# A change to a kernel

A Trainium2 kernel in raw Bass. Each change is traced through the code before it is run; then its result is given, and at the end why.

## The inputs

From the reference program:

~~~python
kernel_name = 'mk_vit_tower_postln_d1_tok_img256_r4_55465c'
~~~

The reference program's inputs, by name, type and shape:

~~~text
x: float32 [4, 1, 1024, 64]
L0_tok_d_gamma_batched: float32 [1024, 1024]
L0_tok_Wq: float32 [64, 64]
L0_tok_bq: float32 [64]
L0_tok_Wk: float32 [64, 64]
L0_tok_bk: float32 [64]
L0_tok_Wv: float32 [64, 64]
L0_tok_bv: float32 [64]
L0_tok_Wo: float32 [64, 64]
L0_tok_bo: float32 [64]
L0_tok_prelu_a: float32 []
L0_attn_W_in: float32 [64, 256]
L0_attn_b_in: float32 [256]
L0_attn_W_conv: float32 [128, 128]
L0_attn_b_conv: float32 [128]
L0_attn_A_log: float32 [128, 16]
L0_attn_W_bc: float32 [128, 32]
L0_attn_b_bc: float32 [32]
L0_attn_W_dt: float32 [128, 128]
L0_attn_b_dt: float32 [128]
L0_attn_W_out: float32 [128, 64]
L0_attn_b_out: float32 [64]
L0_ffn_route_id: int32 [64]
L0_ffn_Wi: float32 [128, 64]
L0_ffn_bi: float32 [128]
L0_ffn_Wr: float32 [2, 16, 128, 128]
L0_ffn_br: float32 [2, 16, 128]
L0_ffn_Ws: float32 [2, 1, 128, 128]
L0_ffn_bs: float32 [2, 1, 128]
L0_ffn_Wo: float32 [64, 128]
L0_ffn_bo: float32 [64]
~~~

## The kernel

This version passes the check below. Parts that the changes do not touch are left out, as marked.

~~~python
from collections import namedtuple
from contextlib import ExitStack
import concourse.bass as bass
from concourse import mybir
F32 = mybir.dt.float32
BF16 = mybir.dt.bfloat16
I32 = mybir.dt.int32
ALU = mybir.AluOpType
ACT = mybir.ActivationFunctionType
AX = mybir.AxisListType
P = 128
IMAGES = 4
# ... lines 13 to 16 left out
HID = 128
EXPERTS = 16
LAYERS = 2
HALF = T // 2
TILES = T // P
GROUPS = 64
# ... lines 23 to 73 left out
    16: (USE_L2,), 17: (USE_L2 + 1,), 19: (USE_OUT2,), 21: (USE_VAR2,), 24: (USE_ROWS,),
}
BESIDE_Y = 2
BESIDE_ACT = {
    7: (USE_OUT1,), 9: (USE_VAR1,), 12: (USE_F0, USE_F0 + 1), 14: (USE_L1,), 15: (USE_L1 + 1,), 16: (USE_L2,),
    17: (USE_L2 + 1,), 19: (USE_OUT2,), 21: (USE_VAR2,), 24: (USE_ROWS,),
}
BESIDE_DVE = {5: (USE_YT,), 6: (USE_YT + 1,), 11: (USE_VAR1,), 23: (USE_VAR2,)}
BESIDE_STORE = 13
HALF_PE = {21: "y", 23: "out1", 25: "var1", 27: "f", 29: "layer1"}
HALF_ACT = {19: "y", 23: "square1", 25: "log1", 27: "f", 29: "layer1"}
HALF_DVE = {22: "y", 26: "var1"}
FULL_Y, FULL_OUT1, FULL_VAR1, FULL_F, FULL_L1, FULL_L2, FULL_OUT2, FULL_VAR2, FULL_ROWS = 1, 3, 4, 5, 7, 9, 11, 12, 13
F_YG, F_IN, F_L1, F_L2 = 1, 2, 3, 4
WARM_STEPS = (*range(2, 13), 19)
BIAS_ROWS = 96
BIAS_STEPS = 6
# ... lines 91 to 106 stand in the diff
            return ctx.enter_context(nc.sbuf_tensor(name, shape, dt))
        def ps(name, shape):
            return ctx.enter_context(nc.psum_tensor(name, shape, F32))
        def sem(name):
            return ctx.enter_context(nc.semaphore(name))
        pack = sb("pack", [P, PACK_COLS])
        gam = sb("gam", [P, TILES, T])
        expert_w = sb("expert_w", [P, LAYERS, EXPERTS + 1, HID])
        group_w = sb("group_w", [P, GROUPS_IMG, LAYERS, HID])
        wvo = sb("wvo", [P, D])
        w_mc = sb("w_mc", [P, INNER])
        b_mc = sb("b_mc", [P, 1])
        neg_a = sb("neg_a", [P, STATES])
        neg_ba = sb("neg_ba", [P, 2])
        route_i = sb("route_i", [BIAS_ROWS, GROUPS], I32)
        route_f = sb("route_f", [BIAS_ROWS, GROUPS])
        route_eq = sb("route_eq", [BIAS_ROWS, GROUPS])
        onehot = sb("onehot", [BIAS_ROWS, GROUPS], BF16)
        bias_w = sb("bias_w", [BIAS_ROWS, LAYERS * HID], BF16)
        route_ok = sb("route_ok", [1, 2, GROUPS])
        route_x = sb("route_x", [1, GROUPS], I32)
# ... lines 128 to 149 left out
        ln_x = sb("ln_x", [P, HALF])
# ... lines 151 to 154 left out
        f = sb("f", [P, T])
        yg = f
        late_w = gam[:, 4:8, :].rearrange("p a (g l h) -> p (a g) l h", l=LAYERS, h=HID)
        spare = gam[:, 1:4, :].rearrange("p a t -> p (a t)")
        half_f = [spare[:, g * HALF:(g + 1) * HALF] for g in range(2)]
        half_x, half_q, half_h1, half_y = ([spare[:, T + (2 * i + g) * HALF // 2:T + (2 * i + g + 1) * HALF // 2]
                                            for g in range(2)] for i in range(4))
        half_res = [gam[:, 0, HALF + g * HALF // 2:HALF + (g + 1) * HALF // 2] for g in range(2)]
        acc_y = ps("acc_y", [P, T])
        slot = ps("decay", [P, T])
        work = ps("work", [P, T])
        acc_r = ps("acc_r", [P, HALF])
        tail = ps("tail", [P, HALF])
        bc_dram = nc.dram_tensor("bc_dram", (IMAGES, 2 * STATES, T), F32, kind="Internal").ap()
        def const(name, rows=P, row0=0):
            at, cols = PACK_AT[name]
            return pack[row0:row0 + rows, at:at + cols]
# ... lines 172 to 177 stand in the diff
        s_rw = sem("expert_weights_loaded")
        s_ones = sem("ones_row_set")
        s_wvo = sem("folded_weights_ready")
        s_mc0 = sem("warm_up_weights_zeroed")
        s_ea = sem("exp_a_ready")
        s_na = sem("neg_a_ready")
        s_neg = sem("negative_bias_and_slope_ready")
        s_rt = sem("route_steps")
        s_ri = sem("route_or_none_ready")
        s_ws = sem("shared_weights_ready")
        s_cw = sem("combined_weights_ready")
        s_gw = [sem(f"group_weights_loaded_{g}") for g in range(2)]
        work_full = sem("work_full")
        work_read = sem("work_read")
        tail_full = sem("tail_full")
        tail_read = sem("tail_read")
        carry_saved = sem("carry_saved")
# ... lines 195 to 226 left out
        s_bias = sem("biases_split")
# ... lines 228 to 353 left out
        def _(sp):
# ... lines 355 to 362 left out
            sp.dma_start(expert_w[:, :, 0:EXPERTS, :], routed_w).then_inc(s_rw, 16)
# ... lines 364 to 367 left out
            def rows(k, row0):
                b, n = k // STEPS, k % STEPS
                if b not in SPLIT:
                    return bc_dram[b, row0 + n, :].partition_broadcast(P)
                first, s = HALF * (n // TILES), 2 * (n % TILES)
                return bc_dram[b, row0 + s:row0 + s + 2, first:first + HALF].partition_broadcast(P)
# ... lines 374 to 391 left out
            def look_up_group(b, g):
                chosen[g] = sp.value_load(route_x[0:1, GROUPS_IMG * b + g:GROUPS_IMG * b + g + 1],
                                          min_val=0, max_val=EXPERTS)
# ... lines 395 to 420 left out
            for p in PHASES:
                for n in range(STEPS):
# ... lines 423 to 441 left out
                    if 0 <= p < ALONE and 4 <= n < 12:
                        if p == 0 and n == 4:
                            sp.wait_ge(s_rt, 6)
# ... lines 445 to 463 left out
        def _(pe):
# ... lines 465 to 539 left out
            def first_from_xc(g):
                pe.wait_ge(first_xc, g + 1)
                if g == 0:
                    pe.wait_ge(s_pack2, 16)
# ... lines 544 to 550 left out
            def centred_weights():
                pe.wait_ge(first_bc_read, 1)
                pe.wait_ge(s_pack2, 16)
                centre64 = const("centre", D)[:, 0:D]
                nc.tensor.matmul(acc_r[:, 128:192], const("w_out_t", D), centre64, start=True, stop=True)
                nc.tensor.matmul(acc_r[:, 192:256], const("w_o_t", D), centre64, start=True, stop=True)
                nc.tensor.matmul(acc_r[:, 256:257], const("centre"), const("b_out"), start=True, stop=True)
                nc.tensor.matmul(acc_r[:, 257:258], const("centre"), const("b_o"), start=True, stop=True)\
# ... lines 559 to 620 left out
            def first_gate_product():
                pe.wait_ge(delta_ready, 2)
                for i, bank in enumerate((tail, acc_r)):
                    nc.tensor.matmul(bank[:, :], const("w_gate")[D * i:D * i + D, :], hT[D * i:D * i + D, 0, :],
                                     start=True, stop=True).then_inc(first_gate, 1)
# ... lines 626 to 644 left out
            def states_out(q):
# ... lines 646 to 652 left out
                for c in range(job.halves * TILES // 2):
                    at, to = job.at % 6 * HALF + c * P, job.first + c * P
                    mm = nc.tensor.matmul(acc_y[:, to:to + P], hc[:, at:at + P], ident,
# ... lines 656 to 662 left out
            def residual(b, use):
                begin_tail(b, use)
                source = hT[:, b % 2, :] if use == USE_OUT1 else h1T[:, :]
                nc.tensor.matmul(tail_at(b, use)[0], const("centre"), source, start=True, stop=False,
# ... lines 667 to 673 left out
            def fill_tail(b, use, part):
# ... lines 675 to 682 left out
                if use in (USE_YT, USE_YT + 1):
                    i = use - USE_YT
                    pe.wait_ge(y_read, b + 1)
                    for c in range(4 * i, 4 * i + 4):
                        mm = nc.tensor.transpose(bank[:, (c % 4) * P:(c % 4 + 1) * P], y_t[:, c * P:(c + 1) * P],
                                                 ident)
# ... lines 689 to 696 left out
                elif use in (USE_VAR1, USE_VAR2):
                    pe.wait_ge(ln_sq, 2 * b + (1 if use == USE_VAR1 else 2))
                    mm = nc.tensor.matmul(bank[:, :], const("average"), ln_q[:, :], start=True, stop=True)
# ... lines 700 to 704 left out
                elif use in (USE_L1, USE_L1 + 1, USE_L2, USE_L2 + 1):
                    layer, i = (use - USE_L1) // 2, (use - USE_L1) % 2
                    if b == 0 and use == USE_L1:
                        pe.wait_ge(s_bias, BIAS_STEPS)
                        pe.wait_ge(s_rt, 3)
# ... lines 710 to 712 left out
                    nc.tensor.matmul(bank[:, :].rearrange("p (g t) -> p g t", t=GROUP),
                                     bias_w[:, layer * HID:(layer + 1) * HID],
                                     onehot[:, first:first + 8].unsqueeze(2).broadcast_to([BIAS_ROWS, 8, GROUP]),
# ... lines 716 to 720 left out
                elif use == USE_ROWS:
                    pe.wait_ge(ln_out, 2 * b + 2)
                    for c in range(TILES // 2):
                        mm = nc.tensor.transpose(bank[:, c * P:(c + 1) * P], ln_y[:, c * P:(c + 1) * P], ident)
                mm.then_inc(tail_filled(b, use)[0], 1)
            def half_residual(g, bank):
# ... lines 727 to 730 left out
                for i in range(2):
                    nc.tensor.matmul(bank[D * i:D * i + D, chunk(0)], const("centre", D, D * g)[:, D * g:D * g + D],
                                     hT[D * g:D * g + D, ALONE % 2, chunk(i)], start=True, stop=False,
                                     skip_group_check=True)
            def half_layer(g, layer, i, bank, columns):
# ... lines 736 to 739 left out
                nc.tensor.matmul(bank[:, columns].rearrange("p (g t) -> p g t", t=GROUP),
                                 bias_w[:, layer * HID:(layer + 1) * HID],
                                 onehot[:, first:first + 4].unsqueeze(2).broadcast_to([BIAS_ROWS, 4, GROUP]),
                                 start=True, stop=False, skip_group_check=True)
                for e in range(4):
                    at = columns.start + e * GROUP
# ... lines 746 to 749 left out
            def half_tail(g, part):
                bank_a, bank_b, bank_c = half_banks(g)
                full = half_full[g]
                if part == "y":
# ... lines 754 to 758 left out
                    for i, bank in enumerate((bank_a, bank_b)):
                        pe.wait_ge(half_y_read[g], 1 + i)
                        for c in range(TILES // 4):
                            at = g * HALF + i * HALF // 2 + c * P
                            mm = nc.tensor.transpose(bank[:, c * P:(c + 1) * P], y_t[:, at:at + P], ident)
# ... lines 764 to 770 left out
                if part == "var1":
                    pe.wait_ge(half_sq[g], 1)
                    nc.tensor.matmul(bank_a[:, chunk(0)], const("average"), half_q[g], start=True, stop=True)\
# ... lines 774 to 779 left out
                if part == "layer1":
                    half_layer(g, 0, 0, bank_a, chunk(0))
                    half_layer(g, 0, 1, bank_b, chunk(0))
                    nc.tensor.matmul(bank_c[:, chunk(0)], const("centre"), half_h1[g], start=True, stop=False,
# ... lines 784 to 794 left out
                if part == "var2":
                    pe.wait_ge(half_sq[g], 2)
                    nc.tensor.matmul(bank_b[:, chunk(0)], const("average"), half_q[g], start=True, stop=True)\
                        .then_inc(full, 1)
                if part == "rows":
                    pe.wait_ge(half_out[g], 2)
                    for c in range(TILES // 4):
                        mm = nc.tensor.transpose(bank_a[:, c * P:(c + 1) * P], half_y[g][:, c * P:(c + 1) * P], ident)
                    mm.then_inc(full, 1)
            first_head()
            for p in range(IMAGES):
                for n in range(STEPS):
# ... lines 807 to 820 left out
                    for i, (start, end) in enumerate(parts(p, n)):
# ... lines 822 to 825 left out
                                pe.wait_ge(half_y_read[0], 2)
                            keep_warm(acc_y, 1)
                        if p == 0 and n >= 5 and n != 9:
                            if (n, i) == (5, 0):
                                pe.wait_ge(delta_ready, 2)
                            if (n, i) == (10, 0):
                                pe.wait_ge(first_gate_read, 2)
                            keep_warm(tail, 1)
                        for q in ended(start - 4, end - 4):
                            states_out(q)
                        if p == ALONE:
                            for use in BESIDE_PE.get(2 * n + i, ()):
                                fill_tail(BESIDE, use, WHOLE)
                            if 2 * n + i in HALF_PE:
                                if HALF_PE[2 * n + i] == "y":
                                    half_residual(0, half_banks(0)[2])
# ... lines 842 to 847 stand in the diff
                        first_convolution(1)
                    if p == 0 and n == 2:
                        first_from_xc(1)
                    if following is not None and n in SIDE_AT:
                        side_projection(head, SIDE_AT[n])
                    if following is not None and n == STEPS - 1:
                        scores(following, 0)
                    if p != ALONE:
                        for b, m in last_steps(p, n, 0):
# ... lines 857 to 864 stand in the diff
                half_residual(1, half_banks(1)[2])
                for q in ended(TOTAL - 2, TOTAL):
                    states_out(q)
                keep_warm(acc_y, 1)
                half_tail(1, "y")
                half_tail(1, "out1")
                half_tail(0, "layer2a")
                half_tail(1, "var1")
                half_tail(0, "layer2b")
                half_tail(1, "f")
                half_tail(0, "out2")
                half_tail(1, "layer1")
                half_tail(0, "var2")
                half_tail(1, "layer2")
                half_tail(0, "rows")
                half_tail(1, "out2")
                keep_warm(acc_y, 1)
                half_tail(1, "var2")
                keep_warm(acc_y, 3)
                half_tail(1, "rows")
            end_of_program()
# ... lines 886 to 894 stand in the diff
            nc.scalar.activation(neg_ba[:, :], pack[:, at:at + 2], ACT.Copy, scale=-1.0).then_inc(s_neg, 1)
            def decay_exp(q, target, columns):
                job = JOBS[q]
                if job.state == 0 and job.image == 0:
                    act.wait_ge(delta_ready, 2 if job.first else 1)
                    act.wait_ge(s_na, 1)
                elif job.state == 0 and job.first == 0:
                    act.wait_ge(delta_ready, 2 * job.image + 2)
                op = nc.scalar.activation(target, delta[:, job.image % 2, columns], ACT.Exp,
                                          scale=neg_a[:, job.state:job.state + 1])
                op.then_inc(decay_ready, (columns.stop - columns.start) // HALF)
            def own_decay(q):
                made, halves = vector_made(q), JOBS[q].halves
                if made >= 2:
                    act.wait_ge(scan_done, end_of(job_with(vector_made, VECTOR_JOBS, made + halves - 3)))
                decay_exp(q, decay_own[:, two_banks(made, halves)], tokens(q))
            def fill_slot(q):
# ... lines 912 to 915 left out
                for at, halves in ((job.at, 1), (job.at + 1, 1)) if in_halves else ((job.at, job.halves),):
# ... lines 917 to 919 left out
                    columns = slice(first, first + halves * HALF)
                    if on_vector(q):
                        nc.scalar.activation(slot[:, two_banks(at, halves)], u[:, job.image % 2, columns], ACT.Copy)\
                            .then_inc(u_copied, halves)
                    else:
                        decay_exp(q, slot[:, two_banks(at, halves)], columns)
# ... lines 926 to 974 left out
            def first_head():
# ... lines 976 to 978 left out
                act.wait_ge(s_pack2, 16)
# ... lines 980 to 1000 left out
                    .then_inc(prelu_part, 1)
            def convolution(b):
                for i in range(2):
                    at = slice(i * HALF, (i + 1) * HALF)
                    act.wait_ge(work_full, conv_use(b) + i + 1)
                    nc.scalar.activation(xc[:, at], work[:, at], ACT.Silu, bias=b_mc[:, :]).then_inc(work_read, 1)
            def first_gates():
                for i, bank in enumerate((tail, acc_r)):
                    act.wait_ge(first_gate, i + 1)
                    nc.scalar.activation(quarters(gate[:, 0, :])[:, i, :, :], bank[:, :].rearrange("p (g t) -> p g t", g=2),
                                         ACT.Silu, bias=const("b_gate")).then_inc(first_gate_read, 1)
            def gates(b):
                pair, full, read, before = gate_at(b)
                if b >= 2:
                    act.wait_ge(*tail_taken(b - 2, USE_YT + 1))
                for i in range(2):
# ... lines 1017 to 1027 stand in the diff
                    nc.scalar.activation(work[:, at], work[:, at], ACT.Relu, bias=const("b_dt")).then_inc(sp_step, 1)
            def softplus_curve(b):
                act.wait_ge(sp_step, 6 * b - 2)
                nc.scalar.activation(delta[:, b % 2, :], delta[:, b % 2, :], ACT.Exp, scale=-1.0).then_inc(sp_step, 1)
                act.wait_ge(sp_step, 6 * b - 1)
                nc.scalar.activation(delta[:, b % 2, :], delta[:, b % 2, :], ACT.Ln, bias=1.0).then_inc(sp_step, 1)
            def y_out(b):
                act.wait_ge(hc_used, 2 * STEPS * (b + 1))
                nc.scalar.activation(y_t[:, :], acc_y[:, :], ACT.Copy).then_inc(y_read, 1)
            def last_part(b, n):
                if n == 1:
                    y_out(b)
                if n in ACT_TAIL:
                    take_tail(b, ACT_TAIL[n])
            def take_tail(b, use):
                bank = tail_at(b, use)[0]
                if use in (USE_OUT1, USE_OUT2):
# ... lines 1045 to 1050 left out
                    nc.scalar.activation(ln_x[:, :], bank[:, :], ACT.Identity, bias=bias)\
# ... lines 1052 to 1078 left out
            def half_tail(g, part):
                bank_a, bank_b, bank_c = half_banks(g)
                full = half_full[g]
                if part == "y":
# ... lines 1083 to 1085 left out
                    for i in range(2):
                        columns = slice(g * HALF + i * HALF // 2, g * HALF + (i + 1) * HALF // 2)
                        nc.scalar.activation(y_t[:, columns], acc_y[:, columns], ACT.Copy).then_inc(half_y_read[g], 1)
# ... lines 1089 to 1112 left out
                if part in ("layer1", "layer2", "layer2a", "layer2b"):
                    second = part != "layer1"
                    for i, bank in enumerate((bank_a, bank_b)):
                        if i == 1 if g or part == "layer2b" else part == "layer1" or i == 0:
                            act.wait_ge(full, (FULL_L2 if second else FULL_L1) + i)
                            nc.scalar.activation(half_f[g][:, chunk(i)], bank[:, chunk(second)], ACT.Relu)\
                                .then_inc(half_f_ready[g][i], 1)
                if part == "rows":
                    act.wait_ge(full, FULL_ROWS)
                    nc.scalar.activation(half_res[g], bank_a[:, chunk(0)], ACT.Copy).then_inc(half_rows[g], 1)
            first_head()
            for p in PHASES:
                for n in range(STEPS):
                    head, following, k = step_of(p, n)
                    if head is not None and head > 1 and n == 9:
                        convolution(head)
                    for i, (start, end) in enumerate(parts(p, n)):
# ... lines 1130 to 1142 stand in the diff
                                prelu_parts(head)
                            if head > 1 and n == 9:
                                gates(head)
# ... lines 1146 to 1153 stand in the diff
                            next_evictions((0, 1, 2))
                        if p == 0 and (n, i) == (1, 0):
                            next_evictions((3,))
                        if p == 0 and (n, i) == (2, 0):
                            act.preload_act_table_set("silu_and_others")
                            first_silu(1)
                            act.preload_act_table_set("natural_log_exp_and_others")
                        if p == 0 and (n, i) == (3, 0):
                            act.wait_ge(first_bc, 2)
                            nc.scalar.activation(first_bc_rows(1), first_bc_bank[1], ACT.Identity, bias=const("b_bc"))\
                                .then_inc(first_bc_read, 1)
                            first_softplus(1)
                        if i == 0 and following is not None and n in SIDE_AT:
                            side_eviction(head, SIDE_AT[n])
                        for q in ended(start, end):
                            if JOBS[q].halves == 1 and JOBS[q].first == 0:
                                save_carry(q)
# ... lines 1171 to 1183 left out
                        act.preload_act_table_set("silu_and_others")
            def end_of_program():
                half_tail(1, "y")
                half_tail(1, "square1")
                half_tail(0, "layer2a")
                half_tail(1, "log1")
                half_tail(0, "layer2b")
                half_tail(1, "f")
                half_tail(0, "square2")
                half_tail(1, "layer1")
                half_tail(0, "log2")
                half_tail(1, "layer2")
                half_tail(0, "rows")
                half_tail(1, "square2")
                half_tail(1, "log2")
                half_tail(1, "rows")
            end_of_program()
        @block.gpsimd
        def _(pool):
            def combine_weights():
                pool.wait_ge(s_pack2, 16)
                for layer in range(LAYERS):
                    at = PACK_AT["w_s"][0] + layer * HID
                    nc.gpsimd.tensor_tensor(expert_w[:, layer, EXPERTS, :], pack[:, at:at + HID], ident, ALU.add)\
                        .then_inc(s_ws, 1)
                pool.wait_ge(s_ws, 2)
                pool.wait_ge(s_rw, 16)
                for layer in range(LAYERS):
                    w = expert_w[:, layer, 0:EXPERTS, :]
                    nc.gpsimd.tensor_tensor(w, w, expert_w[:, layer, EXPERTS, :].unsqueeze(1)
                                            .broadcast_to([P, EXPERTS, HID]), ALU.add).then_inc(s_cw, 1)
                pool.wait_ge(s_cw, 2)
                pool.sem_inc(s_cw, 1)
            def drive(q):
                job, made = JOBS[q], gpsimd_made(q)
                k = job.at // 2
                if job.state == 1 and (job.first == 0 or job.image == 0):
                    pool.wait_ge(u_ready, u_made(job.image, job.first))
                pool.wait_ge(b_loaded[k % 3], 16 * (k // 3 + 1))
                if made + job.halves > 6:
                    pool.wait_ge(scan_done, end_of(job_with(gpsimd_made, GPSIMD_JOBS, made + job.halves - 7)))
                nc.gpsimd.tensor_tensor(ub[:, ring(made, job.halves)], u[:, job.image % 2, tokens(q)],
                                        b_row[:, ring(job.at, job.halves)], ALU.mult).then_inc(ub_ready, job.halves)
            def weigh(q):
# ... lines 1228 to 1233 left out
                nc.gpsimd.tensor_tensor(hc[:, here], h[:, here], c_row[:, here], ALU.mult).then_inc(hc_ready, job.halves)
# ... lines 1235 to 1245 left out
        def _(dve):
# ... lines 1247 to 1250 left out
            dve.wait_ge(setup_full, 1)
            nc.vector.tensor_copy(wvo[:, :], acc_y[:, 0:D]).then_inc(s_wvo, 1)
            dve.wait_ge(s_wvo, 1)
            dve.sem_inc(setup_read, 1)
            dve.wait_ge(s_ea, 1)
            nc.vector.tensor_scalar(neg_a[:, :], neg_a[:, :], -1.0, None, ALU.mult).then_inc(s_na, 1)
            def folded_weights():
                dve.wait_ge(setup_full, 2)
                dve.wait_ge(s_pack, 16)
                nc.vector.tensor_copy(w_mc[:, :], slot[:, HALF:HALF + INNER]).then_inc(s_wvo, 1)
                nc.vector.tensor_tensor(b_mc[:, :], slot[:, HALF + INNER:HALF + INNER + 1], const("b_conv"), ALU.add)\
                    .then_inc(s_wvo, 1)
                dve.wait_ge(s_wvo, 3)
                dve.sem_inc(setup_read, 1)
            def first_evictions():
                dve.wait_ge(first_full, 3)
                nc.vector.tensor_copy(kT[:, HALF:T], work[:, HALF:T]).then_inc(first_read2, 1)
                dve.wait_ge(first_full, 4)
# ... lines 1269 to 1275 stand in the diff
                    .then_inc(s_rt, 1)
                dve.wait_ge(s_rt, 2)
                nc.vector.tensor_scalar(onehot[:, :], route_eq[:, :], const("always", BIAS_ROWS), None, ALU.max)\
                    .then_inc(s_rt, 1)
                nc.vector.tensor_scalar(route_ok[:, 0, :], route_f[0:1, :], 0.0, None, ALU.is_ge).then_inc(s_rt, 1)
                dve.wait_ge(s_rt, 4)
                nc.vector.scalar_tensor_tensor(out=route_ok[:, 1, :], in0=route_f[0:1, :], scalar=float(EXPERTS - 1),
                                               in1=route_ok[:, 0, :], op0=ALU.is_le, op1=ALU.mult).then_inc(s_rt, 1)
                dve.wait_ge(s_rt, 5)
                nc.vector.scalar_tensor_tensor(out=route_ok[:, 0, :], in0=route_f[0:1, :], scalar=float(EXPERTS),
                                               in1=route_ok[:, 1, :], op0=ALU.subtract, op1=ALU.mult)\
                    .then_inc(s_ri, 1)
                dve.wait_ge(s_ri, 1)
# ... lines 1289 to 1295 stand in the diff
                dve.wait_ge(s_bias, 1)
                nc.vector.tensor_tensor(rest, biases, bias_w[:, :], ALU.subtract).then_inc(s_bias, 1)
                dve.wait_ge(s_bias, 2)
                nc.vector.tensor_copy(bias_w[32:64, :], rest[32:64, :]).then_inc(s_bias, 1)
                nc.vector.tensor_copy(bias_w[64:96, :], rest[64:96, :]).then_inc(s_bias, 1)
                dve.wait_ge(s_bias, 4)
                nc.vector.tensor_tensor(rest[64:96, :], rest[64:96, :], bias_w[64:96, :], ALU.subtract).then_inc(s_bias, 1)
                dve.wait_ge(s_bias, 5)
                nc.vector.tensor_copy(bias_w[64:96, :], rest[64:96, :]).then_inc(s_bias, 1)
            def centred_weights():
                dve.wait_ge(setup_full, 3)
                nc.vector.tensor_copy(w_out_c[:, :], acc_r[:, 128:192])
                nc.vector.tensor_copy(w_o_c[:, :], acc_r[:, 192:256])
                nc.vector.tensor_copy(b_c[:, :], acc_r[:, 256:258]).then_inc(setup_read, 1)
            def drive(q, here, columns, made):
                k, halves = JOBS[q].at // 2, (columns.stop - columns.start) // HALF
                dve.wait_ge(u_copied, made)
                dve.wait_ge(b_loaded[k % 3], 16 * (k // 3 + 1))
                nc.vector.tensor_tensor(slot[:, here], slot[:, here], b_row[:, columns], ALU.mult).then_inc(ub_own, halves)
                dve.wait_ge(ub_own, made)
            def scan_job(q):
                job = JOBS[q]
                for at, halves in ((job.at, 1), (job.at + 1, 1)) if halved(q) else ((job.at, job.halves),):
                    done = at + halves - job.at
                    here = two_banks(at, halves)
                    if on_vector(q):
                        drive(q, here, ring(at, halves), vector_made(q) + done)
                        factor, term = decay_own[:, two_banks(vector_made(q) + at - job.at, halves)], slot[:, here]
# ... lines 1324 to 1339 left out
                    nc.vector.tensor_tensor_scan(h[:, ring(at, halves)], factor, term, initial, ALU.mult, ALU.add)\
                        .then_inc(scan_done, halves)
            def weigh_last():
# ... lines 1343 to 1346 left out
                nc.vector.tensor_tensor(hc[:, here], h[:, here], c_row[:, here], ALU.mult).then_inc(hc_own, 1)
            def weight_scores(b, j):
# ... lines 1349 to 1357 left out
                for i in range(2):
                    at = slice(i * HALF, (i + 1) * HALF)
                    dve.wait_ge(full, before + i + 1)
                    nc.vector.tensor_tensor(mixed[:, j % 2, at], gam[:, j, at], pair[:, at], ALU.mult).then_inc(read, 1)
            def prelu(b):
                dve.wait_ge(prelu_part, 2 * b)
                nc.vector.scalar_tensor_tensor(out=hT[:, b % 2, :], in0=acc_r[:, :], scalar=neg_ba[:, 1:2],
                                               in1=hT[:, b % 2, :], op0=ALU.mult, op1=ALU.add).then_inc(h_ready, 1)
            def first_weigh(r):
                g, j = r // TILES, r % TILES
                part = (0, 1, 2, 2, 3, 3, 3, 3)[j] if g == 0 else 4 + j // 4
                dve.wait_ge(s_gam[part], 16)
                if r >= 2:
                    dve.wait_ge(first_kept, r - 1)
                dve.wait_ge(first_scores, r + 1)
                nc.vector.tensor_tensor(first_mixed(r).rearrange("p (i t) -> p i t", i=2),
                                        gam[:, j, first_half(g)].rearrange("p (i t) -> p i t", i=2), first_pair(r), ALU.mult)\
                    .then_inc(first_weighed, 1)
            def first_prelu(g):
                dve.wait_ge(first_relu, 2 * g + 2)
                nc.vector.scalar_tensor_tensor(out=hT[:, 0, first_columns(g)], in0=first_sum[g][:, 0:QUARTER],
                                               scalar=neg_ba[:, 1:2], in1=hT[:, 0, first_columns(g)], op0=ALU.mult,
                                               op1=ALU.add).then_inc(first_h, 1)
            def first_step_sizes(g):
                here = delta[:, 0, first_half(g)]
                dve.wait_ge(first_sp, 4 * g + 4)
                nc.vector.tensor_tensor(here, first_dt_bank[g], here, ALU.add).then_inc(delta_ready, 1)
# ... lines 1385 to 1390 stand in the diff
                    if r == 0:
                        folded_weights()
                    if r == TILES:
                        first_prelu(0)
                    if r == TILES + 2:
# ... lines 1396 to 1402 stand in the diff
                        scan_job(0)
                centred_weights()
            def step_sizes(b):
                dve.wait_ge(sp_step, 6 * b)
                for i in range(2):
                    at = slice(i * HALF, (i + 1) * HALF)
                    nc.vector.tensor_tensor(delta[:, b % 2, at], work[:, at], delta[:, b % 2, at], ALU.add)\
                        .then_inc(delta_ready, 1)
                dve.wait_ge(delta_ready, 2 * b + 2)
                dve.sem_inc(work_read, 2)
            def inputs(b):
                dve.wait_ge(delta_ready, 2 * b + 2)
                nc.vector.tensor_tensor(u[:, b % 2, :], delta[:, b % 2, :], xc, ALU.mult).then_inc(u_ready, 1)
            def last_part(b, n):
                if n in DVE_TAIL:
                    take_tail(b, DVE_TAIL[n])
            def take_tail(b, use):
                bank = tail_at(b, use)[0]
                if use in (USE_YT, USE_YT + 1):
# ... lines 1422 to 1428 left out
                    nc.vector.tensor_tensor(yg[:, at], gate[:, b % 2, at], bank[:, :], ALU.mult)\
# ... lines 1430 to 1435 left out
                if use in (USE_VAR1, USE_VAR2):
# ... lines 1437 to 1442 left out
                    nc.vector.tensor_tensor(h1T[:, :] if use == USE_VAR1 else ln_y[:, :], ln_x[:, :], bank[:, :],
                                            ALU.mult).then_inc(ln_out, 1)
                    dve.wait_ge(ln_out, count + 1)
                    dve.sem_inc(tail_taken(b, use)[0], 1)
            def half_tail(g, part):
                bank_a, bank_b, bank_c = half_banks(g)
                full = half_full[g]
                if part == "y":
                    for i, bank in enumerate((bank_a, bank_b)):
                        dve.wait_ge(full, FULL_Y + i)
                        at = g * HALF + i * HALF // 2
                        nc.vector.tensor_tensor(half_f[g][:, chunk(i)], gate[:, ALONE % 2, at:at + HALF // 2],
                                                bank[:, chunk(0)], ALU.mult).then_inc(half_f_ready[g][i], 1)
                if part in ("var1", "var2"):
# ... lines 1457 to 1460 left out
                    nc.vector.tensor_tensor((half_y if second else half_h1)[g], half_x[g], bank[:, chunk(0)], ALU.mult)\
                        .then_inc(half_out[g], 1)
                if part == "f":
                    dve.wait_ge(full, FULL_F + 1)
                    nc.vector.tensor_scalar(half_f[g][:, chunk(1)], bank_b[:, chunk(0)], const("b_i"), 0.0, ALU.add, ALU.max)\
# ... lines 1466 to 1472 left out
            for p in PHASES:
                for n in range(STEPS):
                    head, following, k = step_of(p, n)
                    tiles = [j for j in range(TILES) if head is not None and weigh_step(head, j) == n]
                    for i, (start, end) in enumerate(parts(p, n)):
                        for j in tiles[i:i + 1]:
                            weight_scores(head, j)
                        for q in ended(start, end):
                            if q:
                                scan_job(q)
                        if p == ALONE:
                            for b, m in last_steps(p, n, i):
                                last_part(b, m)
                            for use in BESIDE_DVE.get(2 * n + i, ()):
                                take_tail(BESIDE, use)
                            if 2 * n + i in HALF_DVE:
                                half_tail(0, HALF_DVE[2 * n + i])
# ... lines 1490 to 1496 stand in the diff
                    if head is not None and n == 12:
                        step_sizes(head)
                    if head is not None and n == 13:
                        inputs(head)
                    if p != ALONE:
                        for b, m in last_steps(p, n, 0):
                            last_part(b, m)
            def end_of_program():
                weigh_last()
                half_tail(1, "y")
                half_tail(1, "var1")
                half_tail(1, "f")
                half_tail(1, "layer1")
                half_tail(0, "var2")
                half_tail(1, "layer2")
                half_tail(1, "var2")
            end_of_program()
def kernel(**inputs):
# ... lines 1515 to 1521 left out
    packed = np.zeros((P, PACK_COLS), np.float32)
    def place(name, value, row0=0, col0=0):
        at = PACK_AT[name][0] + col0
        packed[row0:row0 + value.shape[0], at:at + value.shape[1]] = value
# ... lines 1526 to 1540 left out
    place("ident", np.eye(P, dtype=np.float32))
# ... lines 1542 to 1550 left out
    place("w_o_t", ffn["Wo"])
    for i in range(2):
        place("b_out", att["b_out"][:, None], D * i)
        place("b_o", ffn["bo"][:, None], D * i)
        place("centre", np.eye(D, dtype=np.float32) - np.float32(1.0 / D), D * i, D * i)
        place("average", np.full((D, D), 1.0 / D, np.float32), D * i, D * i)
# ... lines 1557 to 1559 left out
    for layer in range(LAYERS):
        for i in range(3):
            place("biases", ffn["br"][layer], 32 * i, HID * layer)
            place("biases", ffn["bs"][layer, 0][None, :], 32 * i + EXPERTS, HID * layer)
        place("w_s", ffn["Ws"][layer, 0].T, 0, HID * layer)
    place("expert", np.full((P, 1), -1, np.float32))
    for i in range(3):
        place("expert", np.arange(EXPERTS, dtype=np.float32)[:, None], 32 * i)
        place("always", np.ones((1, 1), np.float32), 32 * i + EXPERTS)
    arrays = {
        "xT": np.ascontiguousarray(a["x"].reshape(IMAGES, T, D).transpose(0, 2, 1)),
        "gammaT": np.ascontiguousarray(tok["d_gamma_batched"].T),
        "packed": packed,
        "routed_w": np.ascontiguousarray(ffn["Wr"].transpose(3, 0, 1, 2)),
        "route": ffn["route_id"],
# ... lines 1575 to 1582 left out
~~~

## The check

Each version is built for the chip and then run in the instruction-level simulator with its race detector on. The run must end, and the outputs must be finite and agree with the reference within bounds. A version can fail by a data race, a semaphore race, a deadlock, NaN or inf, wrong values, a read of memory that it has not written, or a refusal by the build. The simulator fills memory that was never written with NaN and refuses most reads of bytes that still belong to an earlier tile. The race detector takes semaphore waits and drains, with what follows from them, as order. Queue order serves between TensorE's matmuls and transposes, except in the row-tile case below; on another engine it does not order a compute instruction's write after an earlier compute instruction's read, whatever the distance. It also counts as data races, when nothing orders them, two engines on one PSUM bank and 32-partition quadrant, reads included; two matmuls from different row tiles of one tiling mode into one bank and quadrant; and two Pool instructions in which different Q7 cores both read or both write the same 16 partitions, the cores being counted from each operand's start partition. A wait on an engine's compute instruction covers its earlier compute instructions. Most reads of SBUF or PSUM bytes last written under another tensor's name are refused, padding included.

## Change 1, to the kernel above

~~~diff
--- before.py
+++ after.py
@@ -91,16 +91,17 @@
 PACK = [
     ("w_q", D), ("w_k", P), ("wvb", P), ("wo_tok", D), ("w_main_t", 2 * D), ("w_conv", INNER), ("b_main", 1),
     ("b_conv", 1), ("bo_tok", 1), ("prelu_a", 1), ("eps", 1), ("a_log", STATES),
+    ("biases", LAYERS * HID), ("expert", 1), ("always", 1),
     ("ident", P), ("w_gate", INNER), ("b_gate", 1), ("w_bc", 2 * STATES), ("b_bc", 1),
     ("w_dt", INNER), ("b_dt", 1), ("w_out_t", INNER), ("b_out", 1), ("w_i", HID), ("b_i", 1),
-    ("w_o_t", HID), ("b_o", 1), ("centre", P), ("average", P), ("biases", LAYERS * HID), ("w_s", LAYERS * HID), ("expert", 1), ("always", 1),
+    ("w_o_t", HID), ("b_o", 1), ("centre", P), ("average", P), ("w_s", LAYERS * HID),
 ]
 PACK_AT = {}
 PACK_COLS = 0
 for _name, _cols in PACK:
     PACK_AT[_name] = (PACK_COLS, _cols)
     PACK_COLS += _cols
-PACK_FIRST = PACK_AT["ident"][0]
+PACK_FIRST, PACK_SECOND = PACK_AT["biases"][0], PACK_AT["ident"][0]
 def vit_layer(nc, xT, gammaT, packed, routed_w, route, out):
     with ExitStack() as ctx:
         def sb(name, shape, dt=F32):
@@ -172,6 +173,7 @@
         ident = const("ident")
         s_pack = sem("first_constants_loaded")
         s_pack2 = sem("constants_loaded")
+        s_pack3 = sem("biases_loaded")
         s_gam = [sem(f"gamma_part_loaded_{i}") for i in range(6)]
         s_x = sem("x_loaded")
         s_route = sem("route_loaded")
@@ -842,6 +844,8 @@
                                 half_tail(0, HALF_PE[2 * n + i])
                     if head is not None and n == 9:
                         conv_product(head)
+                        if head == 1:
+                            first_gate_product()
                     if head is not None and n == 10:
                         from_xc(head)
                     if p == 0 and n == 1:
@@ -857,8 +861,6 @@
                             last_part(b, m, LATE)
                     if head is not None and n == 9:
                         gate_product(head)
-                        if head == 1:
-                            first_gate_product()
             def end_of_program():
                 for q in ended(TOTAL - 4, TOTAL - 2):
                     states_out(q)
@@ -886,9 +888,10 @@
         @block.scalar
         def _(act):
             act.dma_start(pack[:, 0:PACK_FIRST], packed[:, 0:PACK_FIRST]).then_inc(s_pack, 16)
-            act.dma_start(pack[:, PACK_FIRST:], packed[:, PACK_FIRST:]).then_inc(s_pack2, 16)
+            act.dma_start(pack[:, PACK_FIRST:PACK_SECOND], packed[:, PACK_FIRST:PACK_SECOND]).then_inc(s_pack3, 16)
+            act.dma_start(route_i[:, :], route.partition_broadcast(BIAS_ROWS)).then_inc(s_route, 16)
+            act.dma_start(pack[:, PACK_SECOND:], packed[:, PACK_SECOND:]).then_inc(s_pack2, 16)
             act.preload_act_table_set("natural_log_exp_and_others")
-            act.dma_start(route_i[:, :], route.partition_broadcast(BIAS_ROWS)).then_inc(s_route, 16)
             act.wait_ge(s_pack, 16)
             nc.scalar.activation(neg_a[:, :], const("a_log"), ACT.Exp).then_inc(s_ea, 1)
             at = PACK_AT["bo_tok"][0]
@@ -1017,11 +1020,11 @@
                     at = slice(i * HALF, (i + 1) * HALF)
                     act.wait_ge(full, before + i + 1)
                     nc.scalar.activation(gate[:, b % 2, at], pair[:, at], ACT.Silu, bias=const("b_gate")).then_inc(read, 1)
-            def softplus_parts(b):
+            def softplus_parts(b, columns=(0, 1)):
                 if b >= 2:
                     act.wait_ge(decay_ready, 2 * STEPS * (b - 1))
                     act.wait_ge(u_ready, u_made(b - 2, HALF))
-                for i in range(2):
+                for i in columns:
                     act.wait_ge(work_full, dt_use(b) + i + 1)
                     at = slice(i * HALF, (i + 1) * HALF)
                     nc.scalar.activation(delta[:, b % 2, at], work[:, at], ACT.Abs, bias=const("b_dt")).then_inc(sp_step, 1)
@@ -1130,13 +1133,17 @@
                         for q in begun(start + 2, end + 2):
                             fill_slot(q)
                         if head == 1:
+                            if (n, i) == (10, 1):
+                                softplus_parts(head, (1,))
+                            if (n, i) == (11, 1):
+                                softplus_curve(head)
                             if (n, i) == (7, 1):
                                 prelu_parts(head)
                             if (n, i) == (9, 0):
                                 convolution(head)
                             if (n, i) == (9, 1):
+                                first_gates()
                                 gates(head)
-                                first_gates()
                                 act.preload_act_table_set("natural_log_exp_and_others")
                         if i == 0 and head is not None:
                             if head > 1 and n == 7:
@@ -1146,8 +1153,8 @@
                                 act.preload_act_table_set("natural_log_exp_and_others")
                             if n == 10:
                                 side_eviction(head, SIDE_BC)
-                                softplus_parts(head)
-                            if n == 11:
+                                softplus_parts(head, (0,) if head == 1 else (0, 1))
+                            if head > 1 and n == 11:
                                 softplus_curve(head)
                         if p == 0 and (n, i) == (0, 1):
                             first_prelu_parts(1)
@@ -1269,7 +1276,7 @@
                 nc.vector.tensor_copy(q2[:, QUARTER:HALF], slot[:, 0:QUARTER]).then_inc(first_read2, 1)
             def routes():
                 dve.wait_ge(s_route, 16)
-                dve.wait_ge(s_pack2, 16)
+                dve.wait_ge(s_pack3, 16)
                 nc.vector.tensor_copy(route_f[:, :], route_i[:, :]).then_inc(s_rt, 1)
                 dve.wait_ge(s_rt, 1)
                 nc.vector.tensor_scalar(route_eq[:, :], route_f[:, :], const("expert", BIAS_ROWS), None, ALU.is_equal)\
@@ -1289,7 +1296,7 @@
                 nc.vector.tensor_scalar(route_x[:, :], route_ok[:, 0, :], float(EXPERTS), None, ALU.add)\
                     .then_inc(s_rt, 1)
             def split_biases():
-                dve.wait_ge(s_pack2, 16)
+                dve.wait_ge(s_pack3, 16)
                 biases = const("biases", BIAS_ROWS)
                 rest = ln_x[0:BIAS_ROWS, 0:LAYERS * HID]
                 nc.vector.tensor_copy(bias_w[:, :], biases).then_inc(s_bias, 1)
@@ -1385,6 +1392,8 @@
                 dve.wait_ge(delta_ready, g + 1)
                 nc.vector.tensor_tensor(u[:, 0, first_half(g)], here, y_t[:, first_half(g)], ALU.mult).then_inc(u_ready, 1)
             def first_head():
+                split_biases()
+                routes()
                 first_evictions()
                 for r in range(2 * TILES):
                     first_weigh(r)
@@ -1396,7 +1405,6 @@
                         dve.wait_ge(first_bc, 1)
                         nc.vector.tensor_scalar(first_bc_rows(0), first_bc_bank[0], const("b_bc"), None, ALU.add)\
                             .then_inc(first_bc_read, 1)
-                        split_biases()
                     if r == TILES + 4:
                         first_step_sizes(0)
                     if r == TILES + 5:
@@ -1490,7 +1498,6 @@
                     if head is not None and n == 8:
                         prelu(head)
                     if p == 0 and n == 1:
-                        routes()
                         first_prelu(1)
                     if p == 0 and n == 4:
                         first_step_sizes(1)
~~~

### Trace

1. Hunks in diff order.
- `PACK`: `biases`, `expert`, `always` move from the end to just before `ident`; `w_s` stays late. `PACK_FIRST` is now the start of `biases`, `PACK_SECOND` the start of `ident`.
- New semaphore `s_pack3`.
- PE: `first_gate_product()` moves from after `gate_product(1)` to right after `conv_product(1)` (banks `tail`, `acc_r`).
- ACT queue: the pack load becomes three DMAs, and the route load goes before the last one.
- `softplus_parts` takes a column list. For head 1 its halves run at (10,0) and (10,1), and the curve at (11,1).
- ACT: `first_gates()` now precedes `gates(1)`.
- DVE: `routes` and `split_biases` wait on `s_pack3` and move to the start of `first_head`.

2. Pack layout. Does any constant land in a piece whose wait does not cover it? `ident` used to start right after `a_log`, and `biases` starts there now, so columns 0 to `PACK_FIRST` hold the same names as before: `w_q` through `a_log`. `pack[:, at:at + 2]` from `bo_tok` still covers `bo_tok` and `prelu_a`, which stay adjacent. The middle piece holds exactly `biases`, `expert`, `always`: 256+1+1 = 258 columns with HID 128 and LAYERS 2. The last piece runs from `ident` to `w_s`. The slices [0:FIRST], [FIRST:SECOND], [SECOND:] are disjoint and complete. On the host, `place` goes through `PACK_AT`, so data follows the names. The Pool reads `w_s` and `ident` after `pool.wait_ge(s_pack2, 16)`, which is still the right piece.

3. The semaphores of the loads. Each of `s_pack`, `s_pack3`, `s_pack2`, `s_route` gets one DMA increment of 16 and is waited at 16. The Trainium skill's DMA page says that only the full 16 means all data landed and warns against two DMAs in flight on one semaphore; here each has its own. That closes the question of a half-landed load.

4. Lost waits: the DVE no longer waits on `s_pack2` itself in the printed lines. Which DVE reads of late constants leaned on it?
- `const("b_bc")` in `first_head` follows `dve.wait_ge(first_bc, 1)`. The PE makes that bank in `first_from_xc(0)`, which has `pe.wait_ge(s_pack2, 16)` first, so the order follows through the PE. The old `split_biases` stood after that read anyway.
- `folded_weights` reads `b_conv`, in the first piece, after `dve.wait_ge(s_pack, 16)`.
- `const("b_i")` in `half_tail` follows `dve.wait_ge(full, FULL_F + 1)`, a PE increment far later on a PE that has waited on `s_pack2`.
- `const("expert")` and `const("always")` sit behind `s_pack3`.
- `first_prelu` reads `neg_ba`, made by ACT, behind `first_relu`.
No uncovered read is printed.

5. `split_biases` first in `first_head`. Its chain: copy to `bias_w`, s_bias=1; wait 1, `rest` subtract, 2; wait 2, copies of rows 32:64 and 64:96, 3 and 4; wait 4, subtract in rows 64:96, 5; wait 5, last copy, 6. The PE waits for `BIAS_STEPS` = 6. Every read after a write has its wait. The two-input ops start in the same quadrant (0 with 0, 64 with 64), so the warning on mixed quadrants in the Trainium skill's VectorE page does not bite.

Is `ln_x` free this early? `rest` is `ln_x[0:96, 0:256]`, written under its own name. The printed later writer is ACT in `take_tail` for OUT1, which depends on DVE `yg` work issued after these operations; a wait on that work covers earlier DVE instructions. If a left-out definition such as that of `first_mixed` used `ln_x` as scratch, it would matter; no printed line shows that. The old place, in the middle of the weighing, also wrote `ln_x` with no wait for a PE reader.

6. `routes` at the start. Its counts: copy 1, equal 2, onehot 3, is_ge 4, stt 5, then `s_ri` 1, and `route_x` 6. SP waits 6 at phase 0, n=4; the PE waits 3 in `USE_L1` of image 0. Both are only met sooner. `route_f`, `route_eq`, `onehot`, `route_ok` and `route_x` are tensors of their own. Could the early waits deadlock? `s_route` and `s_pack3` come from DMAs at the very head of the ACT queue, before any ACT wait. They depend on no DVE result. So the DVE only starts a little later.

7. `first_gate_product` before `gate_product(1)`. Is `acc_r` free? At n=8 the DVE's `prelu(1)` reads `acc_r` and writes `hT[:, 1]`, after `prelu_part`, which ACT raises from its own reading. `conv_product`'s body is left out. However, the folded weights `w_mc` feed `xc` from `hT`, so its product must already follow `h_ready`, and hence the `acc_r` reads. The operation comes after `conv_product(head)` on the same queue. `tail`: `pe.wait_ge(delta_ready, 2)` is inside, and the PE passed it at (5,0) for `keep_warm(tail, 1)`; n=9 is left out of the warm writes. After it, (10,0) waits `first_gate_read` ≥ 2 before `tail` is written again.

Row tiles: i=0 uses rows 0:64 into `tail`, i=1 rows 64:128 into `acc_r`. These are different banks, so the row-tile collision in the Trainium skill's PSUM page does not arise between them. A `pair[:, at]` covering T columns is a two-bank tensor, so `gate_product` does not use `tail` or `acc_r`, each of HALF columns.

8. Agreement of ACT and PE there. PE: conv halves, first gate ×2, then gate halves. ACT: `convolution(1)` at (9,0), then at (9,1) `first_gates` (waits 1, 2), then `gates(1)`. The orders match, and `first_gate_product` needs nothing from ACT at (9,1). Any `work_read` that `gate_product` may want comes from `convolution`, which is earlier on ACT. Both Silu calls still precede the preload of the exp/ln set. A `side_projection` at n=9 now follows the gate product instead of preceding it; `SIDE_AT` is left out, and nothing printed puts 9 in it.

9. Softplus split for head 1. (10,0): side eviction, then `softplus_parts(1, (0,))`, giving sp_step 1, 2. (10,1): fill, then `(1,)`, giving 3, 4. (11,1): the curve waits 6·1−2 = 4, Exp gives 5, waits 5, Ln gives 6. The DVE's `step_sizes(1)` after n=12 waits 6. Every trip occurs once, provided `parts(0, n)` has two entries at 10 and 11; existing tests such as (7,1) and (9,1) rely on the same at neighbouring steps. For head 2 and above, `(0, 1)` and `head > 1 and n == 11` keep the old path.

Could the delay block anyone? Fills at (10,1) and (11,1) come before the postponed parts, and the DVE's scans before n=12 do not need those parts. Outside `softplus_curve(1)` and `step_sizes(1)`, `delta[:, 1]` is read only after `delta_ready` 4. In `work`, half 1 waits `dt_use + 2`, and the PE's next use of `work` is held by `work_read`, which the DVE raises after `step_sizes`. No cycle forms.

10. Weighing. No fault is met on the printed lines. The riskiest new accesses are the early `ln_x` scratch write, closed for the printed users by the DVE dependence of OUT1, and the earlier `acc_r` write, closed by `conv_product(head)` needing `hT[:, 1]` from the DVE's prelu. What remains is in left-out aliases and in `SIDE_AT`. The forecast is that it passes.

Verdict before the run: it passes the check (chance of passing: 80 in 100).

### Result

The version passed the check. It also gave the right result on a Trainium2 chip.

## Why change 1 passed

A near version was refused by the build:

~~~text
ValueError: I-3572: Engine Pool is invalid for TensorScalarPtr instruction. Must be DVE. A scalar_tensor_tensor runs only on the Vector engine (DVE), and the compiler refuses the program. Use nc.vector.scalar_tensor_tensor
  line 1201, in vit_layer: @block.gpsimd
  line 1272, in _: combine_weights()
  line 1244, in combine_weights: routes()
  line 1215, in routes: nc.gpsimd.scalar_tensor_tensor(out=route_ok[:, 1, :], in0=route_f[0:1, :], scalar=float(EXPERTS - 1),
~~~

From that version to this one (the hunks that bear on the fault; 10 others are left out):

~~~diff
--- before.py
+++ after.py
@@ -1201,39 +1208,4 @@
         @block.gpsimd
         def _(pool):
-            def routes():
-                pool.wait_ge(s_route, 16)
-                pool.wait_ge(s_pack2, 16)
-                nc.gpsimd.tensor_copy(route_f[:, :], route_i[:, :]).then_inc(s_rt, 1)
-                pool.wait_ge(s_rt, 1)
-                nc.gpsimd.tensor_scalar(route_eq[:, :], route_f[:, :], const("expert", BIAS_ROWS), None, ALU.is_equal)\
-                    .then_inc(s_rt, 1)
-                pool.wait_ge(s_rt, 2)
-                nc.gpsimd.tensor_scalar(onehot[:, :], route_eq[:, :], const("always", BIAS_ROWS), None, ALU.max)\
-                    .then_inc(s_rt, 1)
-                nc.gpsimd.tensor_scalar(route_ok[:, 0, :], route_f[0:1, :], 0.0, None, ALU.is_ge).then_inc(s_rt, 1)
-                pool.wait_ge(s_rt, 4)
-                nc.gpsimd.scalar_tensor_tensor(out=route_ok[:, 1, :], in0=route_f[0:1, :], scalar=float(EXPERTS - 1),
-                                               in1=route_ok[:, 0, :], op0=ALU.is_le, op1=ALU.mult).then_inc(s_rt, 1)
-                pool.wait_ge(s_rt, 5)
-                nc.gpsimd.scalar_tensor_tensor(out=route_ok[:, 0, :], in0=route_f[0:1, :], scalar=float(EXPERTS),
-                                               in1=route_ok[:, 1, :], op0=ALU.subtract, op1=ALU.mult)\
-                    .then_inc(s_ri, 1)
-                pool.wait_ge(s_ri, 1)
-                nc.gpsimd.tensor_scalar(route_x[:, :], route_ok[:, 0, :], float(EXPERTS), None, ALU.add)\
-                    .then_inc(s_rt, 1)
-            def split_biases():
-                pool.wait_ge(s_pack2, 16)
-                biases = const("biases", BIAS_ROWS)
-                rest = ln_x[0:BIAS_ROWS, 0:LAYERS * HID]
-                nc.gpsimd.tensor_copy(bias_w[:, :], biases).then_inc(s_bias, 1)
-                pool.wait_ge(s_bias, 1)
-                nc.gpsimd.tensor_tensor(rest, biases, bias_w[:, :], ALU.subtract).then_inc(s_bias, 1)
-                pool.wait_ge(s_bias, 2)
-                nc.gpsimd.tensor_copy(bias_w[32:64, :], rest[32:64, :]).then_inc(s_bias, 1)
-                nc.gpsimd.tensor_copy(bias_w[64:96, :], rest[64:96, :]).then_inc(s_bias, 1)
-                pool.wait_ge(s_bias, 4)
-                nc.gpsimd.tensor_tensor(rest[64:96, :], rest[64:96, :], bias_w[64:96, :], ALU.subtract).then_inc(s_bias, 1)
-                pool.wait_ge(s_bias, 5)
-                nc.gpsimd.tensor_copy(bias_w[64:96, :], rest[64:96, :]).then_inc(s_bias, 1)
             def combine_weights():
                 pool.wait_ge(s_pack2, 16)
@@ -1242,6 +1214,4 @@
                     nc.gpsimd.tensor_tensor(expert_w[:, layer, EXPERTS, :], pack[:, at:at + HID], ident, ALU.add)\
                         .then_inc(s_ws, 1)
-                routes()
-                split_biases()
                 pool.wait_ge(s_ws, 2)
                 pool.wait_ge(s_rw, 16)
@@ -1305,4 +1275,39 @@
                 dve.wait_ge(first_full, 4)
                 nc.vector.tensor_copy(q2[:, QUARTER:HALF], slot[:, 0:QUARTER]).then_inc(first_read2, 1)
+            def routes():
+                dve.wait_ge(s_route, 16)
+                dve.wait_ge(s_pack3, 16)
+                nc.vector.tensor_copy(route_f[:, :], route_i[:, :]).then_inc(s_rt, 1)
+                dve.wait_ge(s_rt, 1)
+                nc.vector.tensor_scalar(route_eq[:, :], route_f[:, :], const("expert", BIAS_ROWS), None, ALU.is_equal)\
+                    .then_inc(s_rt, 1)
+                dve.wait_ge(s_rt, 2)
+                nc.vector.tensor_scalar(onehot[:, :], route_eq[:, :], const("always", BIAS_ROWS), None, ALU.max)\
+                    .then_inc(s_rt, 1)
+                nc.vector.tensor_scalar(route_ok[:, 0, :], route_f[0:1, :], 0.0, None, ALU.is_ge).then_inc(s_rt, 1)
+                dve.wait_ge(s_rt, 4)
+                nc.vector.scalar_tensor_tensor(out=route_ok[:, 1, :], in0=route_f[0:1, :], scalar=float(EXPERTS - 1),
+                                               in1=route_ok[:, 0, :], op0=ALU.is_le, op1=ALU.mult).then_inc(s_rt, 1)
+                dve.wait_ge(s_rt, 5)
+                nc.vector.scalar_tensor_tensor(out=route_ok[:, 0, :], in0=route_f[0:1, :], scalar=float(EXPERTS),
+                                               in1=route_ok[:, 1, :], op0=ALU.subtract, op1=ALU.mult)\
+                    .then_inc(s_ri, 1)
+                dve.wait_ge(s_ri, 1)
+                nc.vector.tensor_scalar(route_x[:, :], route_ok[:, 0, :], float(EXPERTS), None, ALU.add)\
+                    .then_inc(s_rt, 1)
+            def split_biases():
+                dve.wait_ge(s_pack3, 16)
+                biases = const("biases", BIAS_ROWS)
+                rest = ln_x[0:BIAS_ROWS, 0:LAYERS * HID]
+                nc.vector.tensor_copy(bias_w[:, :], biases).then_inc(s_bias, 1)
+                dve.wait_ge(s_bias, 1)
+                nc.vector.tensor_tensor(rest, biases, bias_w[:, :], ALU.subtract).then_inc(s_bias, 1)
+                dve.wait_ge(s_bias, 2)
+                nc.vector.tensor_copy(bias_w[32:64, :], rest[32:64, :]).then_inc(s_bias, 1)
+                nc.vector.tensor_copy(bias_w[64:96, :], rest[64:96, :]).then_inc(s_bias, 1)
+                dve.wait_ge(s_bias, 4)
+                nc.vector.tensor_tensor(rest[64:96, :], rest[64:96, :], bias_w[64:96, :], ALU.subtract).then_inc(s_bias, 1)
+                dve.wait_ge(s_bias, 5)
+                nc.vector.tensor_copy(bias_w[64:96, :], rest[64:96, :]).then_inc(s_bias, 1)
             def centred_weights():
                 dve.wait_ge(setup_full, 3)
@@ -1388,4 +1393,6 @@
                 nc.vector.tensor_tensor(u[:, 0, first_half(g)], here, y_t[:, first_half(g)], ALU.mult).then_inc(u_ready, 1)
             def first_head():
+                split_biases()
+                routes()
                 first_evictions()
                 for r in range(2 * TILES):
~~~

Both orders the change could most easily have broken are kept. First, the DVE now runs `split_biases()` and `routes()` before `first_evictions()`. Their `dve.wait_ge(s_pack3, 16)` and `dve.wait_ge(s_route, 16)` rest on DMAs that ACT issues before its first wait, so nothing closes a circle. `expert`, `always` and `biases` lie exactly in the piece that raises `s_pack3`.

Second, `first_gate_product()` writes `tail` and `acc_r` sooner. ACT's `first_gates()` moved ahead of `gates(head)` to match, and the PE waits `first_gate_read` at 2 before it warms `tail` again.

The near version shows what the choice of engine prevents. There `routes()` and `split_biases()` stood in the Pool block, called from `combine_weights()`, and `nc.gpsimd.scalar_tensor_tensor(out=route_ok[:, 1, :]` was refused: "Must be DVE". This version issues the same step as `nc.vector.scalar_tensor_tensor` and takes the two calls out of `combine_weights()`.

The rule comes from the message: a `scalar_tensor_tensor` runs only on the Vector engine. How the Pool form's other instructions would fare is not run.

The trace in hindsight. The forecast was right. Step 6 decided it for the moved `routes()`, and step 7 for the gate product; neither asked which engine may run `scalar_tensor_tensor`, the rule the near version broke.

Step 8 is loose in "now follows the gate product instead of preceding it": this holds of `first_gate_product()`, which moved ahead of `side_projection`, but is false of `gate_product(head)`, which still comes after it.

Steps 5, 7, 9 and 10 rested in part on left-out lines: `first_mixed`, the bodies of `conv_product` and `gate_at`, and the fills. The pass settles for the checker the early `ln_x` write, the earlier `acc_r` write and the place of `SIDE_AT`; the correct result on the chip was seen as well. The counts 258, `s_rt` 6, `s_bias` 6 and `sp_step` 6 recount correctly.

To carry over. When small setup work moves earlier or to another engine, check that each instruction is allowed on that engine (a `scalar_tensor_tensor` is refused on Pool), and that every semaphore it then waits on is raised by work that does not depend on it.
